# A change to a kernel

A Trainium2 kernel in raw Bass. Each change is traced through the code before it is run; then its result is given, and at the end why.

## The inputs

From the reference program:

~~~python
kernel_name = 'mk_xattn_ffn_d4_seqx_r8_530e8c'
~~~

The reference program's inputs, by name, type and shape:

~~~text
x: float32 [4, 256, 256]
itok_BxS_13_99985: int32 [4, 256]
ctx_2048: float32 [4, 256, 256]
L0_ffn_w1: float32 [682, 256]
L0_ffn_w3: float32 [682, 256]
L0_ffn_w2: float32 [256, 682]
L1_xattn_w: float32 [256]
L1_xattn_u: float32 [256]
L1_ffn_gate_weight: float32 [64, 256]
L1_ffn_inv_mapping: int32 [8, 8]
L1_ffn_mask_up_W: float32 [8, 256, 8]
L1_ffn_gate_W: float32 [8, 176, 256]
L1_ffn_gate_qa: float32 [8, 8, 8, 256]
L1_ffn_gate_qb: float32 [8, 8, 176, 8]
L1_ffn_gate_scale: float32 [8, 176]
L1_ffn_up_W: float32 [8, 176, 256]
L1_ffn_up_qa: float32 [8, 8, 8, 256]
L1_ffn_up_qb: float32 [8, 8, 176, 8]
L1_ffn_up_scale: float32 [8, 176]
L1_ffn_down_W: float32 [8, 256, 176]
L1_ffn_down_qa: float32 [8, 8, 8, 176]
L1_ffn_down_qb: float32 [8, 8, 256, 8]
L1_ffn_down_scale: float32 [8, 256]
L1_ffn_sh_gate_W: float32 [352, 256]
L1_ffn_sh_up_W: float32 [352, 256]
L1_ffn_sh_down_W: float32 [256, 352]
L2_xattn_Wq: float32 [256, 256]
L2_xattn_bq: float32 [256]
L2_xattn_Wkv: float32 [256, 512]
L2_xattn_bkv: float32 [512]
L2_xattn_Wp: float32 [256, 256]
L2_xattn_bp: float32 [256]
L2_ffn_w1: float32 [704, 256]
L2_ffn_w2: float32 [704, 256]
L2_ffn_w3: float32 [256, 704]
L3_xattn_Wq: float32 [256, 256]
L3_xattn_Wg: float32 [256, 256]
L3_xattn_bg: float32 [256]
L3_xattn_Wkv: float32 [512, 256]
L3_xattn_Wo: float32 [256, 256]
L3_ffn_gate_w: float32 [1024, 256]
L3_ffn_up_w: float32 [1024, 256]
L3_ffn_down_w: float32 [256, 1024]
~~~

## The kernel

This version passes the check below. Parts that the changes do not touch are left out, as marked.

~~~python
from contextlib import ExitStack
import math
import concourse.bass as bass
from concourse import mybir
ALU = mybir.AluOpType
ACT = mybir.ActivationFunctionType
AX = mybir.AxisListType
F32 = mybir.dt.float32
BF16 = mybir.dt.bfloat16
I32 = mybir.dt.int32
P = 128
D = 256
KC = D // P
BATCH = 4
SEQ = 256
TOK = BATCH * SEQ
TT = TOK // P
HALF = 512
TH = TOK // HALF
TOKENS_PER_EXPERT = 12500 // 4
NF = 8
NK = 8
NR = 8
# ... lines 24 to 33 stand in the diff
MX_BLOCK = 32
MX_MAX = 448.0
LN_EPS = 1e-5
def chunks(n):
    return [(a, min(P, n - a)) for a in range(0, n, P)]
def build(nc, a, out, stop=None):
    H0 = a["L0_ffn_w1"].shape[0]
    H1 = a["L1_ffn_sh_gate_W"].shape[0]
    H2 = a["L2_ffn_w1"].shape[0]
    H3 = a["L3_ffn_gate_w"].shape[0]
    with ExitStack() as ctx:
        def sb(name, shape, dt=F32):
            return ctx.enter_context(nc.sbuf_tensor(name, shape, dt))
        def sem(name):
            return ctx.enter_context(nc.semaphore(name))
        ps = ctx.enter_context(nc.psum_tensor("ps", [P, 8, 512], F32))
        x_t = sb("x_t", [P, KC, TOK])
        xn_t = sb("xn_t", [P, KC, TOK])
# ... lines 52 to 57 left out
        ident = sb("ident", [P, P])
# ... lines 59 to 100 left out
        mu_t = c([D])
        rep = c([P])
        sc_rep = c([P])
        group_mask = c([NF])
# ... lines 105 to 109 left out
        gates_f = [c([TOK]) for _ in range(2)]
        moe_at = c.at / 256
# ... lines 112 to 121 stand in the diff
                  no=c([BATCH, SEQ]), e3=c([BATCH, SEQ]), e4=c([BATCH, SEQ]), num=c([BATCH, SEQ]),
                  den=c([BATCH, SEQ]))
        c = Cut(0)
# ... lines 125 to 132 stand in the diff
        k_s = c([HEADS, TOK], BF16)
        v_tok = c([TT, D], BF16)
# ... lines 135 to 142 left out
        att_small = dict(amax=c([TT * HEADS]), inv=c([TT * HEADS]), sq=c([TT, HEADS]), sk=c([TT * HEADS]),
# ... lines 144 to 154 left out
        att_pt = c2([4, TT, P], BF16)
# ... lines 156 to 189 left out
        dve_step, act_step, pool_step = sem("dve_step"), sem("act_step"), sem("pool_step")
        const_ready = sem("const_ready")
        load = {n: sem("load_" + n) for n in ("ctx", "x", "tid", "l0", "l1", "mu", "wku", "inv", "moe0", "moe1",
                                               "l2x", "l2", "l3x", "l3")}
        turned, evac_act, evac_dve = sem("turned"), sem("evac_act"), sem("evac_dve")
        weights_fixed = sem("weights_fixed")
        x_ready = sem("x_ready")
        ln_mean, ln_xc, ln_sq, ln_var, ln_sd, xn_ready = (sem(n) for n in (
            "ln_mean", "ln_xc", "ln_sq", "ln_var", "ln_sd", "xn_ready"))
        hid_ready, act_ready, gated, hid_used, y_ready = (sem(n) for n in (
            "hid_ready", "act_ready", "gated", "hid_used", "y_ready"))
        tern_part, tern_sum = sem("tern_part"), sem("tern_sum")
# ... lines 202 to 217 stand in the diff
        lx_kv, lx_min_r, lx_exp_r, lx_kf, lx_v, lx_sum, lx_bd = (sem(n) for n in (
            "lx_kv", "lx_min_r", "lx_exp_r", "lx_kf", "lx_v", "lx_sum", "lx_bd"))
        lx_qg, lx_qmin_r, lx_act, lx_qf, lx_att, lx_or = (sem(n) for n in (
            "lx_qg", "lx_qmin_r", "lx_act", "lx_qf", "lx_att", "lx_or"))
        xt_turned, xt_copied, xq_ready, xq_turned, xq_copied = (sem(n) for n in (
            "xt_turned", "xt_copied", "xq_ready", "xq_turned", "xq_copied"))
        m_gu, m_act, m_h, m_ht, m_htc, m_o, m_res = (sem(n) for n in (
            "m_gu", "m_act", "m_h", "m_ht", "m_htc", "m_o", "m_res"))
        stored = [sem("stored_even"), sem("stored_odd")]
        groups = []
        def turn_in(rows, nat, dst, wait, fixed):
# ... lines 229 to 235 left out
            for r0, ws in todo:
# ... lines 237 to 239 left out
                groups.append((turns, [(dst[:, :, r0:r0 + n], P, 0, 256, n)], wait, fixed))
# ... lines 241 to 288 left out
        def pe_turn(pe, name):
            for g in range(*marks[name]):
# ... lines 291 to 299 left out
                last.then_inc(turned, 1)
        def copy_out(eng, name, parity):
            for g in range(*marks[name]):
                if g % 2 != parity:
                    continue
                eng.wait_ge(turned, g + 1)
                for dst, m, col, step, n in groups[g][1]:
                    k = dst.shape[1]
                    src = ps[0:m, 6 + g % 2, col:col + k * step].rearrange("p (k n) -> p k n", k=k)[:, :, 0:n]
# ... lines 309 to 319 left out
        l0x = dict(name="l0x", n=4 * KC, rows=[P] * 4 * KC,
# ... lines 321 to 325 left out
        unit = 0
        halves = 0
        for s in (l0x, l0, l1, l2):
# ... lines 329 to 340 stand in the diff
        block = ctx.enter_context(nc.Block())
        @block.sync
        def _(sp):
            sp.dma_start(x_nat, a["x"].rearrange("b (c p) d -> p (b c) d", p=P)).then_inc(load["x"], 16)
            sp.dma_start(ctx_nat, a["ctx_2048"].rearrange("b (c p) d -> p (b c) d", p=P)).then_inc(load["ctx"], 16)
            sp.dma_start(tid, a["itok_BxS_13_99985"].rearrange("b s -> (b s)").partition_broadcast(P)
                         ).then_inc(load["tid"], 16)
            def rows_in(dst, src, s):
                full = src.shape[0] // P
                sp.dma_start(dst[:, 0:full, :], src[0:full * P, :].rearrange("(c p) d -> p c d", p=P)).then_inc(s, 16)
                if src.shape[0] % P:
                    sp.dma_start(dst[0:src.shape[0] % P, full, :], src[full * P:, :]).then_inc(s, 16)
            for w, n in zip(w_l0, ("L0_ffn_w1", "L0_ffn_w3", "L0_ffn_w2")):
                rows_in(w, a[n], load["l0"])
            for w, n in zip(w_l1, ("L1_ffn_sh_gate_W", "L1_ffn_sh_up_W", "L1_ffn_sh_down_W")):
                rows_in(w, a[n], load["l1"])
            sp.dma_start(gw_nat[0:NE, :], a["L1_ffn_gate_weight"]).then_inc(load["mu"], 16)
            for k in range(KC):
                sp.dma_start(mu_nat[:, k], a["L1_ffn_mask_up_W"][:, k * P:(k + 1) * P, :].rearrange("f p k -> p f k")
                             ).then_inc(load["mu"], 16)
            sp.dma_start(inv_row[0:NE], a["L1_ffn_inv_mapping"].rearrange("f k -> (f k)").partition_broadcast(NE)
                         ).then_inc(load["inv"], 16)
            def load_slot(f, s):
                b = slots[s]
                done = load[f"moe{s}"]
# ... lines 366 to 387 stand in the diff
            for n, d in (("L1_xattn_w", wk["w"]), ("L1_xattn_u", wk["u"])):
                sp.dma_start(d, a[n].rearrange("(k p) -> p k", p=P),
# ... lines 390 to 396 stand in the diff
                sp.dma_start(d, s.rearrange("(k p) n -> p k n", p=P)).then_inc(load["l2x"], 16)
            bkv = a["L2_xattn_bkv"]
            sp.dma_start(bq_row, a["L2_xattn_bq"].unsqueeze(0)).then_inc(load["l2x"], 16)
            sp.dma_start(bk_row, bkv[0:D].unsqueeze(0)).then_inc(load["l2x"], 16)
            sp.dma_start(att_small["bvp"], bkv[D:2 * D].rearrange("(k p) -> p k", p=P),
                             allow_slow_non_contiguous=True).then_inc(load["l2x"], 16)
            sp.dma_start(att_small["bpp"], a["L2_xattn_bp"].rearrange("(k p) -> p k", p=P),
                             allow_slow_non_contiguous=True).then_inc(load["l2x"], 16)
            sp.wait_ge(x_ready, 2 * LN["l2"] + 2)
            for w, n in zip(w_l2, ("L2_ffn_w1", "L2_ffn_w2", "L2_ffn_w3")):
                rows_in(w, a[n], load["l2"])
            for w, n in zip(lx_nat, ("L3_xattn_Wq", "L3_xattn_Wg", "L3_xattn_Wo", "L3_xattn_Wkv")):
                rows_in(w, a[n], load["l3x"])
            sp.dma_start(bg, a["L3_xattn_bg"].rearrange("(k p) -> p k", p=P),
                             allow_slow_non_contiguous=True).then_inc(load["l3x"], 16)
            sp.wait_ge(x_ready, 2 * LN["l3"] + 2)
# ... lines 413 to 415 left out
            for t in range(TT):
                sp.wait_ge(m_res, t + 1)
                sp.dma_start(rows[t], res[:, t % 2, :]).then_inc(stored[t % 2], 16)
            for s in stored:
                sp.wait_ge(s, 16 * TT // 2)
        @block.gpsimd
        def _(pool):
            made = 0
            def step(ins):
                nonlocal made
# ... lines 426 to 431 stand in the diff
            step(pool.affine_select(out=ident[:, :], in_=ones[:, :], compare_op=ALU.is_equal, fill=0.0, base=0,
                                    pattern=[[-1, P]], channel_multiplier=1))
            step(pool.tensor_copy(ident_b[:, :], ident[:, :]))
# ... lines 435 to 460 left out
            pool.sem_inc(const_ready, 1)
        @block.tensor
        def _(pe):
            def mm(o, l, r, start, stop):
                return pe.matmul(o, l, r, start=start, stop=stop)
# ... lines 466 to 483 left out
            def ffn(s):
                L = LN[s["name"]]
                for h in range(TH):
                    pe.wait_ge(xn_ready, 2 * L + h + 1)
                    def down(i):
# ... lines 489 to 511 left out
            def ternary(n):
                pe.wait_ge(tern_part, n)
                st = tern_s if n == 1 else tern_s2
                mm(ps[:, 4, 0:6], ones[:, :], st[:, 0:6], True, True).then_inc(tern_sum, 1)
# ... lines 516 to 539 left out
            for t in range(TT):
                last = pe.transpose(ps[0:NE, 1 + t // 4, (t % 4) * P:(t % 4 + 1) * P], rt["wd"][:, t, :], ident[:, :])
            last.then_inc(rt_wdt, 1)
            pe.wait_ge(rt_wdt_sb, 1)
            for t in range(TT):
                last = mm(ps[:, 3, t * NE:(t + 1) * NE], rt["wdT"][0:NE, t * P:(t + 1) * P], esel[0:NE, :], True, True)
            last.then_inc(rt_flat, 1)
            pe.wait_ge(rt_gt, 1)
            for t in range(TT):
# ... lines 549 to 639 stand in the diff
            pe.wait_ge(xn_ready, 2 * LN["l2x"] + 2)
            pe.wait_ge(load["l2x"], 16 * 7)
            for t in range(TT):
                for j, (src, w, row) in enumerate(((xn_t, wq2, bq_row), (ctx_t, wkv2, bk_row))):
# ... lines 644 to 647 left out
                    for k in range(KC):
                        mm(o, src[:, k, t * P:(t + 1) * P], w[:, k, 0:D], k == 0, False)
                    mm(o, ones[0:1, :], row, False, True).then_inc(pj_ready, 1)
# ... lines 651 to 658 left out
            for n in range(2 * HEADS):
                src = (q3, k3)[n // HEADS]
# ... lines 661 to 677 left out
            def scores(t, i):
                t, i = t + i // HEADS, i % HEADS
                for kh in range(2):
                    last = mm(ps[:, 2 * (i % 2) + kh, :], q_s[0:3 * HD, i, bass.ds(t * P, P)],
                              k_s[0:3 * HD, i, kh * 512:(kh + 1) * 512], True, True)
                last.then_inc(att_s, 1)
# ... lines 684 to 696 stand in the diff
                    last = mm(ps[:, 6, j * HD:(j + 1) * HD], att_pt[:, j % 4, k, :],
                              v_tok[:, k, j * HD:(j + 1) * HD], k == 0, k == TT - 1)
                if j == HEADS - 1:
                    last.then_inc(att_o, 1)
            def query_tile(t, final):
                for i in range(4, HEADS + 4):
                    if i < HEADS or not final:
                        pe.wait_ge(att_exp, t * HEADS + (i - 1))
                        scores(t, i)
                    values(t, i - 4)
                    if i - 2 < HEADS or not final:
# ... lines 708 to 710 left out
            pe.wait_ge(att_exp, 1)
            scores(0, 2)
            turn_probs(0, 0)
            pe.wait_ge(att_exp, 2)
# ... lines 715 to 719 left out
            pe.wait_ge(att_o_used, TT + 1)
# ... lines 721 to 831 left out
        def _(act):
# ... lines 833 to 842 left out
            def ffn(s, func, scale=None):
                for h in range(TH):
                    for i in range(s["n"]):
# ... lines 846 to 850 left out
                        act.activation(act_buf[0:r, u % 2, :], ps[0:r, 2 * (u % 2), :], func,
                                       scale=1.0 if scale is None else scale[0:r, :]).then_inc(act_ready, 1)
# ... lines 853 to 873 left out
            act.activation(rt["wdT"][0:NE, :].rearrange("p (a b) -> p a b", a=2), ps[0:NE, 1:3, :], ACT.Copy
                           ).then_inc(rt_wdt_sb, 1)
            act.wait_ge(exp_in, 10)
            act.activation(rt["fm"], rt["fm"], ACT.Exp).then_inc(exp_out, 1)
# ... lines 878 to 909 stand in the diff
                if n % 2 == 0:
                    act.wait_ge(head_turned, n + 1)
# ... lines 912 to 914 left out
                    act.activation(dst[0:3 * HD, n % HEADS, :], ps[0:3 * HD, n % 2, :].bitcast(BF16), ACT.Copy
                                   ).then_inc(head_copied, 1)
            def exponentials(t, i):
                act.wait_ge(att_bias, t * HEADS + (i + 1))
                if not (isinstance(t, int) and t * HEADS + i < 2):
                    act.wait_ge(att_round, t * HEADS + (i - 1))
                t, i = t + i // HEADS, i % HEADS
                act.activation(att_e[:, i % 2, :].rearrange("p (a b) -> p a b", a=2),
                               ps[:, 2 * (i % 2):2 * (i % 2) + 2, :], ACT.Exp,
                               bias=att_small["bias"][:, i % 2:i % 2 + 1],
# ... lines 925 to 934 stand in the diff
                        exponentials(t, i)
                    probs_copy(t, i - 2)
# ... lines 937 to 942 left out
            with act.Fori(0, TT - 1) as t:
# ... lines 944 to 969 left out
            for t in range(TT):
# ... lines 971 to 973 left out
                act.activation(h_act.rearrange("p (a b) -> p a b", a=2), ps[:, 0:2, :], ACT.Silu).then_inc(m_act, 1)
# ... lines 975 to 977 left out
                act.activation(hq_t.rearrange("p a b -> p (a b)").rearrange("p (a b) -> p a b", a=2), ps[:, 4:6, :],
                               ACT.Copy).then_inc(m_htc, 1)
        @block.vector
        def _(dve):
            made = 0
            def step(ins):
                nonlocal made
                made += 1
                ins.then_inc(dve_step, 1)
                dve.wait_ge(dve_step, made)
            TS, TTN, STT = dve.tensor_scalar, dve.tensor_tensor, dve.scalar_tensor_tensor
# ... lines 989 to 1001 left out
            def add_y(h, scalar=None):
                y = ps[:, 4:6, :]
                if scalar is None:
                    return TTN(x_t[:, :, tok(h)], y, x_t[:, :, tok(h)], ALU.add)
                return STT(x_t[:, :, tok(h)], y, scalar, x_t[:, :, tok(h)], ALU.mult, ALU.add)
            def ffn(s, gate, y_scale=None):
                for h in range(TH):
# ... lines 1009 to 1017 left out
                    add_y(h, y_scale).then_inc(x_ready, 1)
# ... lines 1019 to 1072 left out
            for k in range(KC):
# ... lines 1074 to 1090 left out
                dve.sem_inc(exp_in, 2)
# ... lines 1092 to 1094 left out
                dve.sem_inc(exp_in, 2)
# ... lines 1096 to 1110 left out
                TTN(xx, xx, W["num"], ALU.add).then_inc(x_ready, 1)
# ... lines 1112 to 1114 left out
            dve.wait_ge(load["inv"], 16)
# ... lines 1116 to 1129 left out
            dve.sem_inc(exp_in, 1)
# ... lines 1131 to 1140 left out
            STT(R["wd"], R["mr"][:, :, 0:NE], -2.0, R["sc"][:, :, 0:NE], ALU.is_equal, ALU.mult).then_inc(rt_wd, 1)
# ... lines 1142 to 1144 left out
            step(dve.tensor_reduce(R["gt"][:, :, NE:GATES], R["fl"].rearrange("p t (f k) -> p t f k", k=NK), AX.X, ALU.add))
            step(TS(R["fm"], R["fl"], 0.0, -1e9, ALU.is_equal, ALU.mult))
            step(TTN(R["fm"], R["fm"], R["fl"], ALU.add))
            step(dve.tensor_reduce(R["gmx"], fm, AX.X, ALU.max))
            step(TTN(fm, fm, b3(R["gmx"], NK), ALU.subtract))
            dve.sem_inc(exp_in, 1)
            dve.wait_ge(exp_out, 10)
            step(dve.tensor_reduce(R["gmx"], fm, AX.X, ALU.add))
            step(dve.reciprocal(R["gmx"], R["gmx"]))
            TTN(R["gt"][:, :, 0:NE].rearrange("p t (f k) -> p t f k", k=NK),
                R["fm"].rearrange("p t (f k) -> p t f k", k=NK),
# ... lines 1156 to 1202 stand in the diff
            ffn(l1, gate_std)
            layer_norm("l2x")
            A = att_small
            for t in range(TT):
                for j in range(2):
# ... lines 1208 to 1211 left out
                    else:
                        TS(q_tok[:, t, :], ps[:, n % 4, 0:D], 1.0 / math.sqrt(HD), None, ALU.mult
# ... lines 1214 to 1223 left out
            TS(vn_t, v_t, ROUND, None, ALU.subtract).then_inc(vn_ready, 1)
# ... lines 1225 to 1259 left out
            def row_bias(t, i):
                n, b = t * HEADS + (i + 1), i % 2
                dve.wait_ge(att_s, n)
                dve.tensor_reduce(A["nm"][:, b:b + 1], ps[:, 2 * b:2 * b + 2, :], AX.XY, ALU.max, negate=True
                                  ).then_inc(att_max, 1)
                dve.wait_ge(att_max, n)
                TS(A["bias"][:, b:b + 1], A["nm"][:, b:b + 1], A["sq"][:, bass.ds(t + i // HEADS, 1), i % HEADS],
                   math.log(255.0), ALU.mult, ALU.add).then_inc(att_bias, 1)
            def rounding(t, j):
                dve.wait_ge(att_exp, t * HEADS + (j + 1))
                if not (isinstance(t, int) and t * HEADS + j < 2):
                    dve.wait_ge(att_t, t * HEADS + (j - 1))
                TS(att_p[:, j % 2, :], att_e[:, j % 2, :], ROUND, ROUND, ALU.add, ALU.subtract).then_inc(att_round, 1)
            def query_tile(t, final):
                for i in range(4, HEADS + 4):
                    if i < HEADS or not final:
# ... lines 1276 to 1286 stand in the diff
                TTN(o_tok[:, bass.ds(t, 1), :].rearrange("p a (h d) -> p (a h) d", d=HD),
                    ps[:, 6, 0:D].rearrange("p (h d) -> p h d", d=HD), b3(A["rz"], HD), ALU.mult
                    ).then_inc(att_o_used, 1)
            dve.sem_inc(att_o_used, 1)
# ... lines 1291 to 1300 left out
            for n in range(4):
                h, k = divmod(n, 2)
                dve.wait_ge(ot_turned, n + 1)
                TS(o_t[:, k, tok(h)], ps[:, n, :], A["sv"][:, k:k + 1], None, ALU.mult).then_inc(ot_copied, 1)
# ... lines 1305 to 1319 left out
            for t in range(TT):
# ... lines 1321 to 1323 left out
                TS(lx_min[:, t % 2, :], ps[:, t % 2, 0:D], 0.0, None, ALU.min).then_inc(lx_min_r, 1)
                dve.wait_ge(lx_exp_r, t + 1)
                STT(kf[:, t, :], ps[:, t % 2, 0:D], 0.0, lx_exp[:, t % 2, :], ALU.max, ALU.add).then_inc(lx_kf, 1)
# ... lines 1327 to 1332 left out
            dve.sem_inc(lx_bd, 1)
            for h in range(TH):
                dve.wait_ge(lx_qg, 2 * h + 1)
                TS(lx_qmin, ps[:, 0:2, :], 0.0, None, ALU.min).then_inc(lx_qmin_r, 1)
                dve.wait_ge(lx_act, 3 * h + 1)
                STT(lx_q, ps[:, 0:2, :], 0.0, lx_qmin, ALU.max, ALU.add).then_inc(lx_qf, 1)
# ... lines 1339 to 1345 left out
                TTN(x_t[:, :, tok(h)], ps[:, 0:2, :], x_t[:, :, tok(h)], ALU.add).then_inc(x_ready, 1)
# ... lines 1347 to 1416 left out
~~~

## The check

Each version is built for the chip and then run in the instruction-level simulator with its race detector on. The run must end, and the outputs must be finite and agree with the reference within bounds. A version can fail by a data race, a semaphore race, a deadlock, NaN or inf, wrong values, a read of memory that it has not written, or a refusal by the build. The simulator fills memory that was never written with NaN and refuses most reads of bytes that still belong to an earlier tile.

## Change 1, to the kernel above

~~~diff
--- before.py
+++ after.py
@@ -24,10 +24,10 @@
 NE = NF * NK
 TOP = 6
 INNER = 176
-IC = 88
-NI = INNER // IC
+REST = INNER - P
+PACK = 64 + REST
 GATES = NE + NF
-SLOT_LOADED = 16 * 15
+SLOT_LOADED = 16 * 21
 HEADS = 16
 HD = D // HEADS
 ROUND = 1.5 * 2.0 ** 23
@@ -112,10 +112,11 @@
         slots = []
         for _ in range(2):
             slots.append(dict(
-                g=c([NI, D]), u=c([NI, D]), d=c([KC, INNER]), qa=c([D]), dqa=c([INNER]),
-                qb=c([NI, P]), dqb=c([KC, NK * NR]), gs=c([NI]), us=c([NI]), ds=c([KC]),
-                gT=c([KC, INNER]), uT=c([KC, INNER]), dT=c([NI, D]), qaT=c([KC, P]), dqbT=c([D]),
-                dqaT=c([NI, NK * NR]), qbT=c([INNER])))
+                main=c([2, D]), rest=c([D]), qa=c([D]),
+                d=c([KC, PACK + P]), dqa=c([PACK + P]), qb=c([P]), qb_rest=c([P]),
+                s_main=c([2]), s_rest=c([1]), s_down=c([KC]),
+                mainT=c([2, KC, P]), restT=c([KC, PACK]), qaT=c([KC, P]), qbT=c([P]), qb_restT=c([PACK]),
+                dqaT=c([64]), dqa_restT=c([64]), dT=c([D]), packT=c([D])))
         c = Cut(0)
         wk = dict(w=c([KC]), u=c([KC]), wb=c([SEQ]), o=c([BATCH, SEQ + 1]), p=c([BATCH, SEQ + 1]),
                   q=c([BATCH, SEQ + 1]), e1=c([BATCH, SEQ]), e2=c([BATCH, SEQ]), ev=c([BATCH, SEQ]),
@@ -125,8 +126,8 @@
         rt = dict(mx=c([TT]), sum=c([TT]), e=c([TT, NE]), sc=c([TT, NE + 2]), top=c([TT, 8]),
                   mr=c([TT, NE + 2]), wd=c([TT, NE]), wdT=c([TOK]), fl=c([TT, NE]), fm=c([TT, NE]),
                   gmx=c([TT * NF]), gt=c([TT, GATES]))
-        moe = dict(xe=c([TH, KC, HALF]), wr=c([HALF]), sr=c([HALF]), aw=c([HALF]), awd=c([HALF]),
-                   s=c([2, HALF]), h=c([NI, HALF]))
+        moe = dict(xe=c([TH, KC, HALF]), wr=c([TH, HALF]), sr=c([TH, HALF]), aw=c([HALF]),
+                   s=c([2, HALF]), h=c([HALF]), pack=c([HALF]))
         assert c.at / 256 < 75
         c = Cut(0)
         q_s = c([HEADS, TOK], BF16)
@@ -202,16 +203,17 @@
         exp_in, exp_out = sem("exp_in"), sem("exp_out")
         rt_logits, rt_wd, rt_wdt, rt_wdt_sb, rt_flat, rt_gt, rt_gatest, rt_gates_sb = (sem(n) for n in (
             "rt_logits", "rt_wd", "rt_wdt", "rt_wdt_sb", "rt_flat", "rt_gt", "rt_gatest", "rt_gates_sb"))
-        moe_masked, moe_fixed, moe_turned, moe_ev_act, moe_ev_dve = (sem(n) for n in (
-            "moe_masked", "moe_fixed", "moe_turned", "moe_ev_act", "moe_ev_dve"))
-        moe_mu, moe_xe, moe_wr, moe_a, moe_aw, moe_h, moe_s, moe_sm, moe_hg, moe_ad, moe_awd, moe_y, moe_x = (
-            sem(n) for n in ("moe_mu", "moe_xe", "moe_wr", "moe_a", "moe_aw", "moe_h", "moe_s", "moe_sm",
-                             "moe_hg", "moe_ad", "moe_awd", "moe_y", "moe_x"))
+        moe_masked, moe_fixed, moe_turn_a, moe_turn_d, moe_ev_act, moe_ev_dve, slots_clear = (sem(n) for n in (
+            "moe_masked", "moe_fixed", "moe_turn_a", "moe_turn_d", "moe_ev_act", "moe_ev_dve", "slots_clear"))
+        (moe_mu, moe_wrm, moe_srm, moe_xe, moe_wr, moe_sr, moe_a, moe_aw, moe_h, moe_s, moe_sm, moe_hg, moe_ad,
+         moe_awd, moe_y, moe_x) = (sem(n) for n in (
+             "moe_mu", "moe_wrm", "moe_srm", "moe_xe", "moe_wr", "moe_sr", "moe_a", "moe_aw", "moe_h", "moe_s",
+             "moe_sm", "moe_hg", "moe_ad", "moe_awd", "moe_y", "moe_x"))
         pj_ready, pj_used, v_ready, qk_split, head_turned, head_copied = (sem(n) for n in (
             "pj_ready", "pj_used", "v_ready", "qk_split", "head_turned", "head_copied"))
         vn_ready, vn_turned, v_copied = sem("vn_ready"), sem("vn_turned"), sem("v_copied")
-        att_s, att_max, att_bias, att_exp, att_round, att_t, att_eva, att_evd, att_o, att_o_used = (sem(n) for n in (
-            "att_s", "att_max", "att_bias", "att_exp", "att_round", "att_t", "att_eva", "att_evd", "att_o",
+        att_s, att_max, att_bias, att_exp, att_round, att_t, att_copied, att_o, att_o_used = (sem(n) for n in (
+            "att_s", "att_max", "att_bias", "att_exp", "att_round", "att_t", "att_copied", "att_o",
             "att_o_used"))
         att_rz = sem("att_rz")
         ot_turned, ot_copied, att_done = sem("ot_turned"), sem("ot_copied"), sem("att_done")
@@ -329,12 +331,6 @@
             s["u0"], s["y0"] = unit, halves
             unit += TH * s["n"]
             halves += TH
-        def by_vector(j):
-            return j % 4 == 3
-        def turned_copied(t, j):
-            if by_vector(j):
-                return att_evd, t * (HEADS // 4) + (j + 1) // 4
-            return att_eva, t * (HEADS * 3 // 4) + (j + 1 - (j + 1) // 4)
         LN = dict(l0x=0, l0=1, wkv=2, l1=3, l2x=4, l2=5, l3x=6, l3=7)
         def tok(h):
             return slice(h * HALF, (h + 1) * HALF)
@@ -366,22 +362,30 @@
                 f1 = bass.ds(f, 1)
                 def go(dst, src, columns=False):
                     sp.dma_start(dst, src, allow_slow_non_contiguous=columns).then_inc(done, 16)
-                go(b["g"][0:IC], a["L1_ffn_gate_W"][f1].rearrange("f (c p) d -> p (f c) d", p=IC))
-                go(b["u"][0:IC], a["L1_ffn_up_W"][f1].rearrange("f (c p) d -> p (f c) d", p=IC))
-                go(b["d"], a["L1_ffn_down_W"][f1].rearrange("f (c p) d -> p (f c) d", p=P))
-                go(b["qa"][0:64], a["L1_ffn_gate_qa"][f1].rearrange("f k r d -> (f k r) d"))
-                go(b["qa"][64:128], a["L1_ffn_up_qa"][f1].rearrange("f k r d -> (f k r) d"))
-                go(b["dqa"][0:64], a["L1_ffn_down_qa"][f1].rearrange("f k r d -> (f k r) d"))
-                for i in range(NI):
-                    for j, n in enumerate(("L1_ffn_gate_qb", "L1_ffn_up_qb")):
-                        go(b["qb"][0:IC, i, 64 * j:64 * j + 64].rearrange("p (k r) -> p k r", k=NK),
-                           a[n][f1, :, i * IC:(i + 1) * IC, :].rearrange("f k p r -> p (f k) r"))
+                for j, (w, qb, qa, sc) in enumerate((
+                        ("L1_ffn_gate_W", "L1_ffn_gate_qb", "L1_ffn_gate_qa", "L1_ffn_gate_scale"),
+                        ("L1_ffn_up_W", "L1_ffn_up_qb", "L1_ffn_up_qa", "L1_ffn_up_scale"))):
+                    r0 = 64 * j
+                    go(b["main"][:, j, :], a[w][f1, 0:P].rearrange("f p d -> p (f d)"))
+                    go(b["rest"][r0:r0 + REST], a[w][f1, P:INNER].rearrange("f p d -> p (f d)"))
+                    go(b["qa"][r0:r0 + 64], a[qa][f1].rearrange("f k r d -> (f k r) d"))
+                    go(b["qb"][:, r0:r0 + 64].rearrange("p (k r) -> p k r", k=NK),
+                       a[qb][f1, :, 0:P, :].rearrange("f k p r -> p (f k) r"))
+                    go(b["qb_rest"][r0:r0 + REST, r0:r0 + 64].rearrange("p (k r) -> p k r", k=NK),
+                       a[qb][f1, :, P:INNER, :].rearrange("f k p r -> p (f k) r"))
+                    go(b["s_main"][:, j:j + 1], a[sc][f1, 0:P].rearrange("f p -> p f"), True)
+                    go(b["s_rest"][r0:r0 + REST], a[sc][f1, P:INNER].rearrange("f p -> p f"), True)
+                down = a["L1_ffn_down_W"][f1].rearrange("f (c p) d -> p (f c) d", p=P)
+                go(b["d"][:, :, PACK:], down[:, :, 0:P])
+                go(b["d"][:, :, 64:PACK], down[:, :, P:INNER])
+                dqa = a["L1_ffn_down_qa"][f1].rearrange("f k r d -> (f k r) d")
+                go(b["dqa"][0:64, PACK:], dqa[:, 0:P])
+                go(b["dqa"][0:64, 64:PACK], dqa[:, P:INNER])
                 for i in range(KC):
-                    go(b["dqb"][:, i, :].rearrange("p (k r) -> p k r", k=NK),
+                    go(b["d"][:, i, 0:64].rearrange("p (k r) -> p k r", k=NK),
                        a["L1_ffn_down_qb"][f1, :, i * P:(i + 1) * P, :].rearrange("f k p r -> p (f k) r"))
-                go(b["gs"][0:IC], a["L1_ffn_gate_scale"][f1].rearrange("f (c p) -> p (f c)", p=IC), True)
-                go(b["us"][0:IC], a["L1_ffn_up_scale"][f1].rearrange("f (c p) -> p (f c)", p=IC), True)
-                go(b["ds"], a["L1_ffn_down_scale"][f1].rearrange("f (c p) -> p (f c)", p=P), True)
+                go(b["s_down"], a["L1_ffn_down_scale"][f1].rearrange("f (c p) -> p (f c)", p=P), True)
+            sp.wait_ge(slots_clear, 1)
             load_slot(0, 0)
             load_slot(1, 1)
             sp.wait_ge(x_ready, 2 * LN["wkv"] + 2)
@@ -390,7 +394,8 @@
                              allow_slow_non_contiguous=True).then_inc(load["wku"], 16)
             with sp.Fori(1, NF // 2) as pair:
                 for s in range(2):
-                    sp.wait_ge(moe_turned, pair * 10 + (5 * s - 5))
+                    sp.wait_ge(moe_turn_a, pair * 4 + (2 * s - 2))
+                    sp.wait_ge(moe_turn_d, pair * 4 + (2 * s - 2))
                     load_slot(pair * 2 + s, s)
             sp.wait_ge(x_ready, 2 * LN["l2x"] + 2)
             for d, s in ((wq2, a["L2_xattn_Wq"]), (wkv2, a["L2_xattn_Wkv"]), (wp2, a["L2_xattn_Wp"])):
@@ -426,6 +431,12 @@
                 made += 1
                 ins.then_inc(pool_step, 1)
                 pool.wait_ge(pool_step, made)
+            for b in slots:
+                step(pool.memset(b["rest"], 0.0))
+                step(pool.memset(b["qb_rest"], 0.0))
+                step(pool.memset(b["dqa"], 0.0))
+                step(pool.memset(b["s_rest"], 0.0))
+            pool.sem_inc(slots_clear, 1)
             step(pool.memset(ones[:, :], 1.0))
             step(pool.memset(mean_w[:, :], 1.0 / D))
             step(pool.memset(eps_col[:, :], LN_EPS))
@@ -549,91 +560,111 @@
                 last = pe.transpose(ps[0:GATES, 1 + t // 4, (t % 4) * P:(t % 4 + 1) * P], rt["gt"][:, t, :], ident[:, :])
             last.then_inc(rt_gatest, 1)
             pe.wait_ge(rt_gates_sb, 1)
-            def turn_slot(pair, s):
-                b, f = slots[s], pair * 2 + s
-                pe.wait_ge(load[f"moe{s}"], pair * SLOT_LOADED + SLOT_LOADED)
+            def turned(m, bank, col, src):
+                n = src.shape[0]
+                return pe.transpose(ps[0:m, bank, col:col + n], src, ident[0:n, 0:n])
+            def turn_first(f, s):
+                b = slots[s]
                 pe.wait_ge(moe_fixed, f + 1)
-                def bank(g):
-                    return 6 + (g + s) % 2
-                def turn(m, g, col, src):
-                    n = src.shape[0]
-                    w = src.shape[0]
-                    return pe.transpose(ps[0:m, bank(g), col:col + w], src, ident[0:n, 0:n])
-                pe.wait_ge(moe_ev_dve, f * 2 + 1)
                 for k in range(KC):
-                    for i in range(NI):
-                        last = turn(P, 0, k * 256 + i * IC, b["g"][0:IC, i, k * P:(k + 1) * P])
-                last.then_inc(moe_turned, 1)
-                pe.wait_ge(moe_ev_act, f * 3 + 1)
+                    turned(P, 1, k * P, b["qa"][:, k * P:(k + 1) * P])
+                turned(PACK, 1, 320, b["dqa"][0:64, 0:PACK])
+                turned(P, 1, 256, b["dqa"][0:64, PACK:]).then_inc(moe_turn_a, 1)
+                for j in range(2):
+                    for k in range(KC):
+                        last = turned(P, 3, (2 * j + k) * P, b["main"][:, j, k * P:(k + 1) * P])
+                last.then_inc(moe_turn_d, 1)
+            def turn_second(f, s):
+                b = slots[s]
                 for k in range(KC):
-                    for i in range(NI):
-                        last = turn(P, 1, k * 256 + i * IC, b["u"][0:IC, i, k * P:(k + 1) * P])
-                last.then_inc(moe_turned, 1)
-                pe.wait_ge(moe_ev_act, f * 3 + 2)
-                for i in range(NI):
-                    for r in range(KC):
-                        last = turn(IC, 2, i * 256 + r * P, b["d"][:, r, i * IC:(i + 1) * IC])
-                last.then_inc(moe_turned, 1)
-                pe.wait_ge(moe_ev_dve, f * 2 + 2)
+                    turned(P, 1, k * PACK, b["rest"][0:PACK, k * P:(k + 1) * P])
+                turned(P, 1, 256, b["qb"])
+                turned(P, 1, 384, b["qb_rest"][0:PACK]).then_inc(moe_turn_a, 1)
                 for k in range(KC):
-                    turn(P, 3, k * P, b["qa"][:, k * P:(k + 1) * P])
-                for r in range(KC):
-                    last = turn(64, 3, 256 + r * P, b["dqb"][:, r, :])
-                last.then_inc(moe_turned, 1)
-                pe.wait_ge(moe_ev_act, f * 3 + 3)
-                for i in range(NI):
-                    turn(P, 4, 256 + i * IC, b["qb"][0:IC, i, :])
-                for i in range(NI):
-                    last = turn(IC, 4, i * 64, b["dqa"][0:64, i * IC:(i + 1) * IC])
-                last.then_inc(moe_turned, 1)
-                pe.wait_ge(moe_ev_act, f * 3 + 4)
-                pe.wait_ge(moe_ev_dve, f * 2 + 3)
-            def expert(f, s):
-                b = slots[s]
-                pe.wait_ge(moe_masked, f + 1)
+                    turned(P, 3, k * P, b["d"][:, k, PACK:])
+                for k in range(KC):
+                    last = turned(PACK, 3, 256 + k * P, b["d"][:, k, 0:PACK])
+                last.then_inc(moe_turn_d, 1)
+            def correction(f, s, h):
+                n = f * 2 + h
+                g = gates_f[s][0:GATES, tok(h)]
+                if h == 0:
+                    pe.wait_ge(moe_masked, f + 1)
+                mm(ps[:, 7, :], rep[0:GATES, :], g, True, True).then_inc(moe_wrm, 1)
+                for o in range(KC):
+                    last = mm(ps[:, o, :], mu_t[0:GATES, o * P:(o + 1) * P], g, True, True)
+                last.then_inc(moe_mu, 1)
+                pe.wait_ge(moe_wr, n + 1)
+                mm(ps[:, 7, :], sc_rep[0:GATES, :], g, True, True).then_inc(moe_srm, 1)
+            def codes(f, s, h):
+                n = f * 2 + h
+                if h == 0:
+                    pe.wait_ge(moe_ev_act, f * 2 + 1)
+                pe.wait_ge(moe_xe, n + 1)
+                for k in range(KC):
+                    last = mm(ps[:, 0, :], slots[s]["qaT"][:, k, :], moe["xe"][:, h, k, :], k == 0, k == KC - 1)
+                last.then_inc(moe_a, 1)
+            def inner(f, s, h, last_expert):
+                n = f * 2 + h
+                b, xe, aw = slots[s], moe["xe"][:, h], moe["aw"]
+                if h == 0:
+                    pe.wait_ge(moe_ev_act, f * 2 + 2)
+                if h == 0:
+                    pe.wait_ge(moe_ev_dve, f * 2 + 2)
+                elif not last_expert:
+                    pe.wait_ge(moe_ev_dve, f * 2 + 3)
+                for k in range(KC):
+                    mm(ps[:, 2, :], b["mainT"][:, 0, k, :], xe[:, k, :], k == 0, False)
+                for k in range(KC):
+                    mm(ps[0:PACK, 4, :], b["restT"][:, k, :], xe[:, k, :], k == 0, False)
+                for k in range(KC):
+                    mm(ps[:, 3, :], b["mainT"][:, 1, k, :], xe[:, k, :], k == 0, False)
+                pe.wait_ge(moe_aw, n + 1)
+                mm(ps[:, 2, :], b["qbT"][0:64, :], aw[0:64, :], False, True).then_inc(moe_h, 1)
+                mm(ps[:, 3, :], b["qbT"][64:128, :], aw[64:128, :], False, True).then_inc(moe_h, 1)
+                mm(ps[0:PACK, 4, :], b["qb_restT"], aw, False, True).then_inc(moe_h, 1)
+            def down_codes(f, s, h):
+                n = f * 2 + h
+                pe.wait_ge(moe_hg, n * 2 + 2)
+                mm(ps[0:64, 2, :], slots[s]["dqaT"], moe["h"], True, False)
+                mm(ps[0:64, 2, :], slots[s]["dqa_restT"][64:PACK, :], moe["pack"][64:PACK, :], False, True
+                   ).then_inc(moe_ad, 1)
+            def result(f, s, h):
+                n = f * 2 + h
+                pe.wait_ge(moe_x, n + 1)
+                for o in range(KC):
+                    mm(ps[:, 5 + o, :], slots[s]["dT"][:, o * P:(o + 1) * P], moe["h"], True, False)
+                pe.wait_ge(moe_awd, n + 1)
+                for o in range(KC):
+                    last = mm(ps[:, 5 + o, :], slots[s]["packT"][0:PACK, o * P:(o + 1) * P], moe["pack"][0:PACK, :],
+                              False, True)
+                last.then_inc(moe_y, 1)
+            def unit(f, s, h, final):
+                ahead = (f, s, 1) if h == 0 else (f + 1, 1 - s, 0)
+                inner(f, s, h, final)
+                if not final or h == 0:
+                    correction(*ahead)
+                down_codes(f, s, h)
+                if not final or h == 0:
+                    codes(*ahead)
+                if not final:
+                    (turn_first, turn_second)[h](f + 1, 1 - s)
+                result(f, s, h)
+            turn_first(0, 0)
+            pe.wait_ge(moe_ev_act, 1)
+            pe.wait_ge(moe_ev_dve, 1)
+            turn_second(0, 0)
+            pe.wait_ge(moe_ev_act, 2)
+            pe.wait_ge(moe_ev_dve, 2)
+            correction(0, 0, 0)
+            codes(0, 0, 0)
+            with pe.Fori(0, NF // 2 - 1) as pair:
+                for s in range(2):
+                    for h in range(TH):
+                        unit(pair * 2 + s, s, h, False)
+            for f in (NF - 2, NF - 1):
                 for h in range(TH):
-                    n = f * 2 + h
-                    g = gates_f[s][0:GATES, tok(h)]
-                    for o in range(KC):
-                        mm(ps[:, o, :], mu_t[0:GATES, o * P:(o + 1) * P], g, True, True)
-                    mm(ps[:, 2, :], rep[0:GATES, :], g, True, True)
-                    mm(ps[:, 3, :], sc_rep[0:GATES, :], g, True, True).then_inc(moe_mu, 1)
-                    pe.wait_ge(moe_xe, n + 1)
-                    xe = moe["xe"][:, h]
-                    for k in range(KC):
-                        last = mm(ps[:, 0, :], b["qaT"][:, k, :], xe[:, k, :], k == 0, k == KC - 1)
-                    last.then_inc(moe_a, 1)
-                    for i in range(NI):
-                        ba, bb = ((1, 2), (3, 0))[i]
-                        pe.wait_ge(moe_wr, n * 2 + (1 + i))
-                        if i:
-                            pe.wait_ge(moe_aw, n + 1)
-                        cs = slice(i * IC, (i + 1) * IC)
-                        for k in range(KC):
-                            mm(ps[0:IC, ba, :], b["gT"][:, k, cs], xe[:, k, :], k == 0, False)
-                        for k in range(KC):
-                            mm(ps[0:IC, bb, :], b["uT"][:, k, cs], xe[:, k, :], k == 0, False)
-                        if i == 0:
-                            pe.wait_ge(moe_aw, n + 1)
-                        mm(ps[0:IC, ba, :], b["qbT"][0:64, cs], moe["aw"][0:64, :], False, True)
-                        mm(ps[0:IC, bb, :], b["qbT"][64:128, cs], moe["aw"][64:128, :], False, True
-                           ).then_inc(moe_h, 1)
-                    for i in range(NI):
-                        pe.wait_ge(moe_hg, n * 2 + (1 + i))
-                        last = mm(ps[0:64, 1, :], b["dqaT"][0:IC, i, :], moe["h"][0:IC, i, :], i == 0, i == NI - 1)
-                    last.then_inc(moe_ad, 1)
-                    pe.wait_ge(moe_x, n + 1)
-                    for o in range(KC):
-                        for i in range(NI):
-                            mm(ps[:, 4 + o, :], b["dT"][0:IC, i, o * P:(o + 1) * P], moe["h"][0:IC, i, :], i == 0, False)
-                    pe.wait_ge(moe_awd, n + 1)
-                    for o in range(KC):
-                        last = mm(ps[:, 4 + o, :], b["dqbT"][0:64, o * P:(o + 1) * P], moe["awd"][0:64, :], False, True)
-                    last.then_inc(moe_y, 1)
-            with pe.Fori(0, NF // 2) as pair:
-                for s in range(2):
-                    turn_slot(pair, s)
-                    expert(pair * 2 + s, s)
+                    unit(f, f % 2, h, f == NF - 1)
             pe.wait_ge(moe_x, 2 * NF + 1)
             ffn(l1)
             layer_norm("l2x")
@@ -684,13 +715,13 @@
             def turn_probs(t, j):
                 pe.wait_ge(att_round, t * HEADS + (j + 1))
                 if not (isinstance(t, int) and t * HEADS + j < 2):
-                    pe.wait_ge(*turned_copied(t, j - 2))
+                    pe.wait_ge(att_copied, t * HEADS + (j - 1))
                 o = ps[:, 4 + j % 2, :].bitcast(BF16)
                 for k in range(TT):
                     last = pe.transpose(o[:, k * P:(k + 1) * P], att_p[:, j % 2, k * P:(k + 1) * P], ident_b[:, :])
                 last.then_inc(att_t, 1)
             def values(t, j):
-                pe.wait_ge(*turned_copied(t, j))
+                pe.wait_ge(att_copied, t * HEADS + (j + 1))
                 if j == 0:
                     pe.wait_ge(att_o_used, t + 1)
                 for k in range(TT):
@@ -878,32 +909,44 @@
             act.wait_ge(rt_gatest, 1)
             act.activation(gates_t[0:GATES, :].rearrange("p (a b) -> p a b", a=2), ps[0:GATES, 1:3, :], ACT.Copy
                            ).then_inc(rt_gates_sb, 1)
-            def turn_slot(pair, s):
-                b, f = slots[s], pair * 2 + s
-                act.wait_ge(moe_turned, f * 5 + 1)
-                act.activation(b["gT"], ps[:, 6 + s % 2, :].rearrange("p (k n) -> p k n", k=KC)[:, :, 0:INNER],
-                               ACT.Copy).then_inc(moe_ev_act, 1)
-                act.wait_ge(moe_turned, f * 5 + 3)
-                act.activation(b["dT"][0:IC], ps[0:IC, 6 + s % 2, :].rearrange("p (k n) -> p k n", k=NI),
-                               ACT.Copy).then_inc(moe_ev_act, 1)
-                act.wait_ge(moe_turned, f * 5 + 5)
-                act.activation(b["dqaT"][0:IC], ps[0:IC, 6 + s % 2, 0:NI * 64].rearrange("p (k n) -> p k n", k=NI),
-                               ACT.Copy)
-                act.activation(b["qbT"], ps[:, 6 + s % 2, 256:256 + INNER], ACT.Copy).then_inc(moe_ev_act, 1)
-            def expert(f, s):
+            def copy_first(f, s):
+                b = slots[s]
+                act.wait_ge(moe_turn_a, f * 2 + 1)
+                act.activation(b["qaT"], ps[:, 1, 0:256].rearrange("p (k n) -> p k n", k=KC), ACT.Copy)
+                act.activation(b["dqa_restT"][0:PACK], ps[0:PACK, 1, 320:384], ACT.Copy)
+                act.activation(b["dqaT"], ps[:, 1, 256:320], ACT.Copy).then_inc(moe_ev_act, 1)
+            def copy_second(f, s):
+                b = slots[s]
+                act.wait_ge(moe_turn_a, f * 2 + 2)
+                act.activation(b["restT"], ps[:, 1, 0:KC * PACK].rearrange("p (k n) -> p k n", k=KC), ACT.Copy)
+                act.activation(b["qbT"], ps[:, 1, 256:384], ACT.Copy)
+                act.activation(b["qb_restT"], ps[:, 1, 384:384 + PACK], ACT.Copy).then_inc(moe_ev_act, 1)
+            def spread(f, s, h):
+                n = f * 2 + h
+                act.wait_ge(moe_wrm, n + 1)
+                act.activation(moe["wr"][:, h, :], ps[:, 7, :], ACT.Copy).then_inc(moe_wr, 1)
+                act.wait_ge(moe_srm, n + 1)
+                act.activation(moe["sr"][:, h, :], ps[:, 7, :], ACT.Copy).then_inc(moe_sr, 1)
+            def unit(f, s, h, final):
+                n = f * 2 + h
+                act.wait_ge(moe_h, n * 3 + 1)
+                act.activation(moe["s"][:, 0, :], ps[:, 2, :], ACT.Silu).then_inc(moe_s, 1)
+                act.wait_ge(moe_h, n * 3 + 3)
+                act.activation(moe["s"][64:PACK, 1, :], ps[0:REST, 4, :], ACT.Silu).then_inc(moe_s, 1)
+                if not final or h == 0:
+                    spread(*((f, s, 1) if h == 0 else (f + 1, 1 - s, 0)))
+                if not final:
+                    (copy_first, copy_second)[h](f + 1, 1 - s)
+            copy_first(0, 0)
+            copy_second(0, 0)
+            spread(0, 0, 0)
+            with act.Fori(0, NF // 2 - 1) as pair:
+                for s in range(2):
+                    for h in range(TH):
+                        unit(pair * 2 + s, s, h, False)
+            for f in (NF - 2, NF - 1):
                 for h in range(TH):
-                    n = f * 2 + h
-                    act.wait_ge(moe_mu, n + 1)
-                    act.activation(moe["wr"], ps[:, 2, :], ACT.Copy).then_inc(moe_wr, 1)
-                    act.activation(moe["sr"], ps[:, 3, :], ACT.Copy).then_inc(moe_wr, 1)
-                    for i in range(NI):
-                        act.wait_ge(moe_h, n * 2 + (1 + i))
-                        act.activation(moe["s"][0:IC, i, :], ps[0:IC, (1, 3)[i], :], ACT.Silu).then_inc(moe_s, 1)
-            act.sem_inc(moe_ev_act, 1)
-            with act.Fori(0, NF // 2) as pair:
-                for s in range(2):
-                    turn_slot(pair, s)
-                    expert(pair * 2 + s, s)
+                    unit(f, f % 2, h, f == NF - 1)
             ffn(l1, ACT.Silu)
             layer_norm("l2x")
             for n in range(2 * HEADS):
@@ -925,10 +968,9 @@
                                scale=att_small["sq"][:, bass.ds(t, 1), i],
                                accum_out=att_small["z"][:, bass.ds(t, 1), i]).then_inc(att_exp, 1)
             def probs_copy(t, j):
-                if not by_vector(j % HEADS):
-                    act.wait_ge(att_t, t * HEADS + (j + 1))
-                    act.activation(att_pt[:, j % 4].rearrange("p a b -> p (a b)"),
-                                   ps[:, 4 + j % 2, :].bitcast(BF16), ACT.Copy).then_inc(att_eva, 1)
+                act.wait_ge(att_t, t * HEADS + (j + 1))
+                act.activation(att_pt[:, j % 4].rearrange("p a b -> p (a b)"),
+                               ps[:, 4 + j % 2, :].bitcast(BF16), ACT.Copy).then_inc(att_copied, 1)
             def query_tile(t, final):
                 for i in range(4, HEADS + 2 if final else HEADS + 4):
                     if i < HEADS or not final:
@@ -1156,47 +1198,75 @@
                 R["gmx"].rearrange("p (t f) -> p t f", f=NF).unsqueeze(3).to_broadcast([P, TT, NF, NK]),
                 ALU.mult).then_inc(rt_gt, 1)
             dve.wait_ge(rt_gates_sb, 1)
-            def turn_slot(pair, s):
-                b, f = slots[s], pair * 2 + s
-                dve.wait_ge(load[f"moe{s}"], pair * SLOT_LOADED + SLOT_LOADED)
+            def scale_and_mask(f, s, round_):
+                b = slots[s]
+                dve.wait_ge(load[f"moe{s}"], round_ * SLOT_LOADED + SLOT_LOADED)
+                for j in range(2):
+                    v = b["qb"][:, 64 * j:64 * j + 64]
+                    TS(v, v, b["s_main"][:, j:j + 1], None, ALU.mult)
+                v = b["qb_rest"][0:PACK]
+                TS(v, v, b["s_rest"][0:PACK], None, ALU.mult)
+                v = b["d"][:, :, 0:64]
+                TTN(v, v, b["s_down"].unsqueeze(2).to_broadcast([P, KC, 64]), ALU.mult).then_inc(moe_fixed, 1)
                 TS(gates_f[s][0:GATES, :], gates_t[0:GATES, :], group_mask[0:GATES, bass.ds(f, 1)], None, ALU.mult
                    ).then_inc(moe_masked, 1)
-                for j, n in enumerate(("gs", "us")):
-                    v = b["qb"][0:IC, :, 64 * j:64 * j + 64]
-                    TTN(v, v, b[n][0:IC, :].unsqueeze(2).to_broadcast([IC, NI, 64]), ALU.mult)
-                TTN(b["dqb"], b["dqb"], b["ds"].unsqueeze(2).to_broadcast([P, KC, 64]), ALU.mult).then_inc(moe_fixed, 1)
-                dve.wait_ge(moe_turned, f * 5 + 2)
-                dve.tensor_copy(b["uT"], ps[:, 6 + (1 + s) % 2, :].rearrange("p (k n) -> p k n", k=KC)[:, :, 0:INNER]
+            def copy_first(f, s):
+                dve.wait_ge(moe_turn_d, f * 2 + 1)
+                dve.tensor_copy(slots[s]["mainT"].rearrange("p a k n -> p (a k n)"), ps[:, 3, :]
                                 ).then_inc(moe_ev_dve, 1)
-                dve.wait_ge(moe_turned, f * 5 + 4)
-                bk = 6 + (1 + s) % 2
-                dve.tensor_copy(b["qaT"], ps[:, bk, 0:256].rearrange("p (k n) -> p k n", k=KC))
-                dve.tensor_copy(b["dqbT"][0:64, :], ps[0:64, bk, 256:512]).then_inc(moe_ev_dve, 1)
-            def expert(f, s):
+            def copy_second(f, s):
+                dve.wait_ge(moe_turn_d, f * 2 + 2)
+                dve.tensor_copy(slots[s]["dT"], ps[:, 3, 0:256])
+                dve.tensor_copy(slots[s]["packT"][0:PACK], ps[0:PACK, 3, 256:512]).then_inc(moe_ev_dve, 1)
+            def corrected(f, s, h):
+                dve.wait_ge(moe_mu, f * 2 + (h + 1))
+                TTN(moe["xe"][:, h], ps[:, 0:2, :], xn_t[:, :, tok(h)], ALU.add).then_inc(moe_xe, 1)
+            def weighted_codes(f, s, h):
+                n = f * 2 + h
+                dve.wait_ge(moe_a, n + 1)
+                dve.wait_ge(moe_wr, n + 1)
+                TTN(moe["aw"], ps[:, 0, :], moe["wr"][:, h, :], ALU.mult).then_inc(moe_aw, 1)
+            def unit(f, s, h, final, round_):
+                n = f * 2 + h
                 M = moe
+                dve.wait_ge(moe_s, n * 2 + 1)
+                dve.wait_ge(moe_sr, n + 1)
+                TTN(M["s"][:, 0, :], M["s"][:, 0, :], M["sr"][:, h, :], ALU.mult).then_inc(moe_sm, 1)
+                dve.wait_ge(moe_sm, n * 2 + 1)
+                dve.wait_ge(moe_h, n * 3 + 2)
+                TTN(M["h"], ps[:, 3, :], M["s"][:, 0, :], ALU.mult).then_inc(moe_hg, 1)
+                v = M["s"][64:PACK, 1, :]
+                dve.wait_ge(moe_s, n * 2 + 2)
+                TTN(v, v, M["sr"][64:PACK, h, :], ALU.mult).then_inc(moe_sm, 1)
+                dve.wait_ge(moe_sm, n * 2 + 2)
+                TTN(M["pack"][64:PACK, :], ps[64:PACK, 4, :], v, ALU.mult).then_inc(moe_hg, 1)
+                ahead = (f, s, 1) if h == 0 else (f + 1, 1 - s, 0)
+                if not final or h == 0:
+                    corrected(*ahead)
+                dve.wait_ge(moe_ad, n + 1)
+                TTN(M["pack"][0:64, :], ps[0:64, 2, :], M["wr"][0:64, h, :], ALU.mult).then_inc(moe_awd, 1)
+                if not final or h == 0:
+                    weighted_codes(*ahead)
+                if not final:
+                    (copy_first, copy_second)[h](f + 1, 1 - s)
+                dve.wait_ge(moe_y, n + 1)
+                TTN(x_t[:, :, tok(h)], ps[:, 5:7, :], x_t[:, :, tok(h)], ALU.add).then_inc(moe_x, 1)
+                if h == 1 and round_ is not None:
+                    scale_and_mask(f + 2, s, round_)
+            dve.sem_inc(moe_x, 1)
+            scale_and_mask(0, 0, 0)
+            copy_first(0, 0)
+            copy_second(0, 0)
+            scale_and_mask(1, 1, 0)
+            corrected(0, 0, 0)
+            weighted_codes(0, 0, 0)
+            with dve.Fori(0, NF // 2 - 1) as pair:
+                for s in range(2):
+                    for h in range(TH):
+                        unit(pair * 2 + s, s, h, False, pair + 1)
+            for f in (NF - 2, NF - 1):
                 for h in range(TH):
-                    n = f * 2 + h
-                    dve.wait_ge(moe_mu, n + 1)
-                    TTN(M["xe"][:, h], ps[:, 0:2, :], xn_t[:, :, tok(h)], ALU.add).then_inc(moe_xe, 1)
-                    dve.wait_ge(moe_a, n + 1)
-                    dve.wait_ge(moe_wr, n * 2 + 2)
-                    TTN(M["aw"], ps[:, 0, :], M["wr"], ALU.mult).then_inc(moe_aw, 1)
-                    for i in range(NI):
-                        dve.wait_ge(moe_s, n * 2 + (1 + i))
-                        TTN(M["s"][0:IC, i, :], M["s"][0:IC, i, :], M["sr"][0:IC, :], ALU.mult).then_inc(moe_sm, 1)
-                        dve.wait_ge(moe_sm, n * 2 + (1 + i))
-                        TTN(M["h"][0:IC, i, :], ps[0:IC, (2, 0)[i], :], M["s"][0:IC, i, :], ALU.mult
-                            ).then_inc(moe_hg, 1)
-                    dve.wait_ge(moe_ad, n + 1)
-                    TTN(M["awd"][0:64, :], ps[0:64, 1, :], M["wr"][0:64, :], ALU.mult).then_inc(moe_awd, 1)
-                    dve.wait_ge(moe_y, n + 1)
-                    add_y(h).then_inc(moe_x, 1)
-            dve.sem_inc(moe_ev_dve, 1)
-            dve.sem_inc(moe_x, 1)
-            with dve.Fori(0, NF // 2) as pair:
-                for s in range(2):
-                    turn_slot(pair, s)
-                    expert(pair * 2 + s, s)
+                    unit(f, f % 2, h, f == NF - 1, None)
             def gate_std(h, i, r, s, ga, up, hid):
                 return TTN(hid, up, s, ALU.mult)
             dve.wait_ge(moe_x, 2 * NF + 1)
@@ -1276,11 +1346,6 @@
                         row_bias(t, i)
                     if i - 1 < HEADS or not final:
                         rounding(t, i - 1)
-                    j = i - 3
-                    if by_vector(j) and j < HEADS:
-                        dve.wait_ge(att_t, t * HEADS + (j + 1))
-                        dve.tensor_copy(att_pt[:, j % 4].rearrange("p a b -> p (a b)"),
-                                        ps[:, 4 + j % 2, :].bitcast(BF16)).then_inc(att_evd, 1)
                 dve.wait_ge(att_o, t + 1)
                 dve.reciprocal(A["rz"], A["z"][:, bass.ds(t, 1), :].rearrange("p a h -> p (a h)")).then_inc(att_rz, 1)
                 dve.wait_ge(att_rz, t + 1)
~~~

### Trace

1. Hunks in order.
- Constants: IC/NI become REST=48, PACK=112; SLOT_LOADED=16*21.
- Slot dict re-cut (main, rest, d, dqa, qb, qb_rest, scales, transposed forms).
- `moe` dict: wr and sr doubled by half; h single; pack added.
- Semaphores: moe_turn_a/d, slots_clear, moe_wrm/srm/sr, att_copied.
- by_vector removed.
- SP slot loads and waits rewritten.
- Pool memsets of rest, qb_rest, dqa, s_rest.
- PE MoE becomes a pipeline on banks 0-7.
- ACT MoE: copies bank 1, reads banks 2, 4, 7.
- DVE MoE: copies bank 3, reads banks 0, 1, 2, 3, 4, 5, 6.
- Attention: every probs copy goes to ACT.

2. Space. A slot was 4230 floats. Now 512+256+256+480+240+128+128+5+512+224+256+128+112+64+64+256+256 = 3877, so it shrinks. rt is 4848 floats and moe is 2048+1024+1024+512+1024+512+512 = 6656; 11504/256 = 44.9, under `assert c.at / 256 < 75`. Closed.

3. Load count. Per j there are 7 transfers, so 14; down 2, dqa 2, the KC loop 2, s_down 1: 21. This agrees with SLOT_LOADED. The wait on round r is r*336+336, one slot's semaphore each. Closed.

4. Are there unwritten bytes? `rest` rows 48:64 come only from the memset, as do qb_rest off its two blocks, dqa columns 0:64, and s_rest 48:64. `sp.wait_ge(slots_clear, 1)` puts the loads after the memsets, each of which is waited through `pool_step`. `turned(PACK, 1, 320, b["dqa"][0:64, 0:PACK])` therefore gives zeros on partitions 0-63 and the rest on 64-111, matching `dqa_restT[64:PACK]`. Closed.

5. Shapes. restT puts gate on PSUM partitions 0-47 and up on 64-111 of bank 4. The Silu reads `ps[0:REST, 4, :]` and writes `s[64:PACK, 1]`: 48 lanes both ways, starts 0 and 64. DVE multiplies ps[64:112,4] with s and sr at 64:112. pack holds awd in 0:64 and h in 64:112; packT holds the dqb transpose in 0:64 and down's rest in 64:112. The algebra is right. All operands are legal: PSUM is read only by ACT and DVE, one PSUM input per DVE op.

6. Does the local `def turned` in the PE block hide the semaphore `turned`? `def pe_turn(pe, name)` stands at build level, so its `then_inc(turned, 1)` takes build's name. Printed lines in the PE block use it only after the def. Closed.

7. Slot reload. For pair=1, s=0 the SP waits turn_a and turn_d ≥ 2, the second turn of f=0; for pair=3, s=1, ≥ 12, which is 2f+2 for f=5. The natural buffers are then consumed. DVE's reads of the scales precede moe_fixed, which precedes the turns. Closed.

8. Progress. PE unit 0: inner needs aw 1; correction(0,0,1) needs moe_wr 2 from ACT after its two Silus; down_codes needs hg 2; codes needs xe 2, which DVE does after hg 2; the turn needs moe_fixed 2, done before DVE's units; result needs moe_x 1 and awd 1. Middle f=3: turn_first(4) needs moe_fixed 5, given at the end of unit (2,1). Last: unit (7,1) has no ahead part on any engine. moe_x ends at 17 = 2*NF+1. No cycle.

9. Bank 2: Silu read, then down_codes behind hg; DVE's awd read, then the next inner behind `moe_awd`. Bank 4: read by ACT and DVE before hg 2n+2, next written after it. Banks 5-6: `moe_x`. Bank 0: inner waits `moe_aw` before the next correction. Bank 3: h=0 waits ev_dve 2f+2; h=1 waits 2f+3, the copy_first of f+1. These close.

10. Bank 1. turn_second(f) writes it in unit (f-1,1); ACT's copy raises ev_act to 2f+2; inner at h=0 waits `moe_ev_act, f * 2 + 2` before correction(f,s,1) writes banks 0-1. Closed for h=0. At h=1 the analogous writer is turn_first(f+1), issued at the end of unit (f,0), with ACT's copy_first(f+1) raising ev_act to 2f+3. What holds back correction(f+1,1-s,0) in unit (f,1)?

Run f=0. After turn_first(1), PE does result(0,0,0): moe_x ≥ 1, moe_awd ≥ 1. Then inner(0,0,1): the ev_act wait is under `if h == 0` and is skipped; ev_dve ≥ 3 is DVE's copy of bank 3; moe_aw ≥ 2 is DVE's product. Then correction(1,1,0): `pe.wait_ge(moe_masked, f + 1)` is ≥ 2, met by scale_and_mask(1,1,0) before the loop. Then it writes bank 7, then banks 0 and 1. The wait for ev_act ≥ 3 is in codes(1,1,0), after that write.

11. Is ev_act 3 implied through another engine? DVE reaches moe_aw 2 by moe_a 2 and moe_wr 2, and ev_dve 3 by turn_d 3. In ACT's unit (0,0) the order is Silu, Silu, wr copy (moe_wr 2), sr copy (moe_sr 2), copy_first(1). Both later ACT reads follow moe_wr 2. DVE asks for moe_sr 2 only at the start of its unit (0,1), whose products PE awaits in down_codes, after the correction. So nothing orders ACT's three reads of bank 1 before PE's matmul into bank 1.

12. Bank 7 has the same gap. `act.activation(moe["sr"][:, h, :], ps[:, 7, :], ACT.Copy)` for n=1 is followed by PE's `mm(ps[:, 7, :], rep...)` of correction(1,1,0), with no wait on moe_sr ≥ 2 or a later ACT increment. At h=0 the ev_act 2f+2 wait covers it, as copy_second follows the spread in ACT's FIFO; at h=1 nothing does. In program order on PE this is the first unordered write. The Trainium skill's PSUM page says two engines on one bank × quadrant at once collide, with no arbitration. Time separation is several matmuls and a DVE round trip, so values may well come out right, but there is no edge.

13. Remaining buffers: wr[h] is rewritten two units on, after result waited awd; sr[h] and s are covered by hg; aw by moe_a; h and pack by PE order plus moe_h; gates_f by moe_y. Attention: att_copied rises once per j in order, so t*16+j+1 counts properly; att_pt slot j%4 is re-copied only after turn_probs, which follows earlier values on PE, though its call lines are partly left out.

14. The missing order in unit (f,1) recurs for each f from 0 to 6 and does not depend on the schedule. A detector that asks for an ordering edge reports bank 7 or bank 1, PE against ACT, at f=0. Values, progress and build show no fault. The forecast is a data race; the doubt is only whether the detector needs real overlap.

Verdict before the run: it fails with a data race (chance of passing: 14 in 100).

### Result

The version failed with a data race.

~~~text
PsumBankConflict: PSUM bank conflict (core 0): PE WRITE(ps) and the earlier Activation READ(ps) both use PSUM bank 7, partitions 0-31, and nothing orders them: the earlier instruction is Activation instruction #78 and engine PE is only synchronized with Activation instructions through #77.
Prior Instruction I-3406 : ACT Activation wait:S[moe_srm]>=1 out=[dt.float32@arena_set+7920:[[38400, 128], [1, 512]]] in=[dt.float32@ps_set+3584:[[4096, 128], [1, 512]], 0, 1, 0] func=ActivationFunctionType.Copy  update:S[moe_sr]++1
Current Instruction I-900 :  PE Matmult out=[dt.float32@ps_set+3584:[[4096, 128], [1, 512]]] in=[dt.float32@arena_set+26505:[[38400, 72], [1, 512]], dt.float32@arena_set+24384:[[38400, 72], [1, 128]]] start_tensor_calc=True stop_tensor_calc=True tile_size=(128, 128) tile_position=(0, 0)  update:S[moe_wrm]++1
~~~

## Trying a fix

Step 12 names the bank and the missing `moe_sr` wait, but calls h=0 covered; the message shows f=0, h=0 is not. Activation #78, waiting `moe_srm` >= 1, is the n=0 `sr` copy in `spread(0, 0, 0)`. ACT issues it after `copy_second(0, 0)`, so `moe_ev_act` 2 precedes it. PE's `moe_aw` 1 implies only `moe_wr` 1, which is #77. PE's `mm(ps[:, 7, :], rep...)` of `correction(0, 0, 1)` is therefore unordered. The change's single bank 7 for both products set this off. PE needs `moe_sr` >= 2f+h+1 before each look-ahead correction. Bank 1 (steps 10 and 11) needs `moe_ev_act` >= 2f+h+2: 2f+3 at h=1, and the already held 2f+2 at h=0. One place in `unit` serves both.

~~~diff
--- before.py
+++ after.py
@@ -644,4 +644,6 @@
                 inner(f, s, h, final)
                 if not final or h == 0:
+                    pe.wait_ge(moe_sr, f * 2 + (h + 1))
+                    pe.wait_ge(moe_ev_act, f * 2 + (h + 2))
                     correction(*ahead)
                 down_codes(f, s, h)
~~~

Both waits name ACT work that comes before the correction: the `sr` copy of n is in ACT's previous unit or the prologue, and so is the slot copy that raises `moe_ev_act` to n+2. PE has already issued its inputs, so no cycle arises. The last correction asks for 15 and 16, both reached. ACT alone increments each semaphore. The remaining risk is a second hidden fault in the pipeline or in left-out attention lines. Chance of passing: 86 in 100.

The patched version passed the check.

The pass confirms both waits together; the patched version was not run on a chip. It cures the fault: `moe_sr` 1 closes n=0. For n from 1, `moe_ev_act` n+2 already follows that `sr` copy, so the `moe_sr` wait is redundant there, as the `moe_ev_act` wait is at h=0. No run tested either wait alone. At h=1, PE gives up running the correction beside ACT's `copy_first`. No other printed place needs mending.

## Why change 1 failed

The rule, from the message and the PSUM page, is that two engines' accesses to one bank and quadrant must be ordered. In the earlier kernel `sr` was read from bank 3, and `moe_wr, n * 2 + (1 + i)` covered both copies.

On a chip (not run) the PSUM page says an overlap collides unarbitrated, and a late read would take the next `rep` product in place of the `sc_rep` product. The intervening matmuls and DVE work make overlap uncertain.

The trace in hindsight. The trace's forecast of a data race was right. Step 12 decided it by naming the missing `moe_sr` wait on bank 7, but it cleared the pair reported. Its "At h=0 the ev_act 2f+2 wait covers it" is false for f=0; it holds for f from 1, where the spread comes before the slot copy.

Its "this is the first unordered write", said of correction(1,1,0), is false: `correction(0, 0, 1)` comes earlier.

The result settles step 14's doubt: a missing edge is enough for the detector. The bank 1 gap of steps 10 and 11 stands in the code, was not reached by the failing run, and is closed in the patched version. Step 13's attention part rested partly on left-out lines.

To carry over. When a software pipeline reuses one PSUM bank for successive matmuls, check that each rewrite is ordered after the last read by another engine, by its own wait or through a chain of waits, and recheck it in the prologue, where the reading engine's order may differ from the loop's.
